# A change to a kernel

A Trainium2 kernel in raw Bass. Each change is traced through the code before it is run; then its result is given, and at the end why.

## The inputs

From the reference program:

~~~python
kernel_name = 'mk_conv_preact_d4_conv_nchw64_r2_c9aec5'
~~~

The reference program's inputs, by name, type and shape:

~~~text
x: float32 [4, 32, 96, 96]
L0_conv_w_qkv: float32 [96, 32]
L0_conv_rel_h: float32 [1, 14, 1, 4]
L0_conv_rel_w: float32 [1, 1, 14, 4]
L1_conv_W_ih: float32 [512, 32]
L1_conv_W_hh: float32 [512, 128]
L1_conv_b_ih: float32 [512]
L1_conv_b_hh: float32 [512]
L1_conv_W_lin: float32 [32, 128]
L1_conv_b_lin: float32 [32]
L2_conv_p_w: float32 [18, 32, 3, 3]
L2_conv_p_b: float32 [18]
L2_conv_m_w: float32 [9, 32, 3, 3]
L2_conv_m_b: float32 [9]
L2_conv_conv_w: float32 [32, 32, 3, 3]
L3_conv_M: float32 [8, 8]
~~~

## The kernel

This version passes the check below. Parts that the changes do not touch are left out, as marked.

~~~python
from contextlib import ExitStack
import concourse.bass as bass
from concourse import mybir
F32 = mybir.dt.float32
BF16 = mybir.dt.bfloat16
I32 = mybir.dt.int32
U32 = mybir.dt.uint32
ALU = mybir.AluOpType
ACT = mybir.ActivationFunctionType
AX = mybir.AxisListType
P = 128
B, C, H, W = 4, 32, 96, 96
HALO = 3
XROWS = HALO + H + 21
GN_EPS = 1e-5
XPARTS = 3
STATS = 24
def instance_stats(eng, x_rows, stats, mean_var, sem, loaded):
    flat = x_rows.rearrange("p h w -> p (h w)")
    n = H * W // 512
    for i in range(n):
        if i % (n // len(loaded)) == 0:
            eng.wait_ge(loaded[i // (n // len(loaded))], 16)
        eng.bn_stats(stats[:, 6 * i:6 * i + 6], flat[:, 512 * i:512 * (i + 1)]).then_inc(sem, 1)
    eng.wait_ge(sem, n)
    eng.bn_aggr(mean_var, stats[:, 0:6 * n]).then_inc(sem, 1)
    return n + 1
def known_stats(eng, pieces, mean_var, sem):
    eng.bn_aggr(mean_var, pieces[:, :]).then_inc(sem, 1)
    return 1
def is_first(i):
    return isinstance(i, int) and i == 0
def wait_apart(eng, sem, value, passed):
    eng.wait_ge(sem, value)
    eng.sem_inc(passed, 1)
BLOCK = 8
WIN = BLOCK + 2 * HALO
HEADS = 4
D = C // HEADS
NB = 6
KEYS = WIN * WIN
HKEYS = KEYS // 2
QS = BLOCK * BLOCK
NHB = H // BLOCK
SCOLS = NB * BLOCK + 2 * HALO
NTERM = 6
ROWS = NTERM * 2 * D
NFILL = 6
MISC = 13
def halo_attention_layer(nc, x_in, x, w_q, w_k, w_v, rel, head_mask, head_rows, identity, k_parts, q_parts,
                         stats_out):
    ctx = ExitStack()
    with ctx:
        def sb(name, shape, dt=F32):
            return ctx.enter_context(nc.sbuf_tensor("l0_" + name, shape, dt))
        def sem(name):
            return ctx.enter_context(nc.semaphore("l0_" + name))
# ... lines 58 to 68 left out
        ident = sb("ident", [P, P])
# ... lines 70 to 84 left out
        def ps(name):
            return ctx.enter_context(nc.psum_tensor("l0_" + name, [P, 512], F32))
        s_ps = [ps(f"s{i}") for i in range(2)]
        st_ps = [ctx.enter_context(nc.psum_tensor(f"l0_st{i}", [P, 1024], F32)) for i in range(2)]
# ... lines 89 to 94 left out
        pool_passed = sem("pool_passed")
# ... lines 96 to 129 left out
        EARLY = 13
        LOADS = 2
        STORES = 6
        USES = ([("q", 0), ("k", 0), ("k", 1)], [("k", 2), ("o", 0)], [("o", 1), ("v", 0)], [("v", 1), ("v", 2)])
        K_TERMS = (slice(0, 3), slice(3, 5), slice(5, 6))
        Q_TERMS = (slice(0, 3), slice(3, 5), slice(5, 6))
        x_img = x[:, HALO:HALO + H, :]
        def use_number(G, b, s):
            order = [u for u in (0, 1, "max", 2) if u == "max" or u < len(USES[b])]
            return G * MISC + (EARLY + sum(1 + len(USES[a]) for a in range(b)) + order.index(s))
        def last_use(b, s):
            b, s = (b, s - 1) if s else ((b - 1) % B, 2)
            return (b, s, *USES[b][s]) if s < len(USES[b]) else None
        block = ctx.enter_context(nc.Block())
        @block.sync
        def _(sp):
# ... lines 146 to 156 left out
            def store_k(G, half, i):
                sp.wait_ge(k_split, 3 * G + i + 1)
                terms = K_TERMS[i]
                sp.dma_start(k_parts[half, :, terms, :],
                             kp[:, i].rearrange("p b n -> p (b n)").unsqueeze(1).to_broadcast(
                                 [P, terms.stop - terms.start, NB * KEYS])).then_inc(parts_stored, 16)
            def store_q(G, half):
                sp.wait_ge(q_split, G + 1)
                for terms in Q_TERMS:
                    sp.dma_start(q_parts[half, :, terms, :],
                                 qp[:, 0:terms.stop - terms.start].rearrange("p i b s q -> p i (b s q)")).then_inc(parts_stored, 16)
            def load_stacks(G, half, load, used):
                wait_apart(sp, parts_stored, 16 * STORES * (G + 1), sp_passed)
                if used is not None:
                    sp.wait_ge(st_done, used)
                rows = slice(P // 2 * load, P // 2 * (load + 1))
                for stacks, parts in ((kst[0:ROWS, half, load].rearrange("p b a k n -> p (b a) (k n)"), k_parts),
                                      (qst[0:ROWS, half, load].rearrange("p b a k s q -> p (b a) (k s q)"), q_parts)):
                    sp.dma_start(stacks, parts[half, rows].rearrange("(g r) t n -> (r t) g n", r=2 * D)).then_inc(
                        stacked[half][load], 16)
            def place_maxima(U, par, half, b):
                sp.wait_ge(m_split, 2 * U + 2)
                for i in range(2):
                    sp.dma_start(qst[ROWS + i:ROWS + i + 1, half, b // 2, b % 2],
                                 mparts[0:2 * NB, par, i, :]).then_inc(m_placed[b], 16)
# ... lines 182 to 190 left out
            with sp.Fori(0, NHB) as hb:
                for half in range(2):
                    G = hb * 2 + half
                    for b in range(B):
                        U = G * B + b
# ... lines 196 to 214 left out
        def _(pool):
# ... lines 216 to 226 left out
            def windows(G, half):
                wait_apart(pool, strip_ready, G + 1, pool_passed)
                for blk in range(NB):
                    ins = pool.tensor_copy(xwin[:, half, blk, :].rearrange("p (i j) -> p i j", j=WIN),
                                           strip[:, half, :, BLOCK * blk:BLOCK * blk + WIN])
                ins.then_inc(win_ready, 1)
            def splits(G):
                if not is_first(G):
                    pool.wait_ge(parts_stored, 16 * STORES * G)
                wait_apart(pool, k32_ready, 3 * G + 3, pool_passed)
                pool.tensor_copy(kp[:, 0], k32[:, :, :]).then_inc(k_split, 1)
                pool.wait_ge(q_part, 2 * G + 1)
# ... lines 239 to 251 left out
            def add_attention(hb, G, half, i):
                if i == 0:
                    pool.wait_ge(strip_ready, G + 4 - half)
                pool.wait_ge(recip_done, 2 * G + i + 3)
                pool.tensor_tensor(sums_in[:, i, 0, :], sums_in[:, i, 0, :], sums_in[:, i, 1, :], ALU.mult).then_inc(quot_done, 1)
                pool.wait_ge(quot_done, 2 * G + i + 1)
                rows = x_img[:, bass.ds(hb * BLOCK + i * (BLOCK // 2), BLOCK // 2), NB * BLOCK * half:NB * BLOCK * (half + 1)]
                pool.tensor_tensor(rows, sums_in[:, i, 0, :].rearrange("p (i c) -> p i c", i=BLOCK // 2), rows,
                                   ALU.add).then_inc(x_added, 1)
                pool.wait_ge(x_added, 2 * G + i + 4)
            def body(hb, first=False):
                for half in range(2):
                    G = hb * 2 + half
                    splits(G + 2)
                    if not (first and half == 0):
                        for i in range(2):
                            add_attention(hb - (1 - half), G - 1, 1 - half, i)
                    pool.wait_ge(misc_done, use_number(G, 3, 1) + 1)
                    windows(G + 3, 1 - half)
# ... lines 271 to 276 left out
        def _(act):
# ... lines 278 to 283 left out
            def part_k(G):
                act.wait_ge(k_rest, G + 1)
                act.activation(kp[:, 1], k32[:, :, :], ACT.Copy).then_inc(k_split, 1)
            def part_q(G, i):
                if i == 0:
                    if not is_first(G):
                        act.wait_ge(parts_stored, 16 * STORES * G)
                    act.wait_ge(q32_ready, 2 * G + 2)
                else:
                    act.wait_ge(q_rest, G + 1)
                act.activation(qp[:, i], q32[:, :, :, :], ACT.Copy).then_inc(q_part, 1)
            def read_q(G, n):
                act.wait_ge(misc_done, n + 1)
                if not is_first(G):
                    act.wait_ge(q_split, G)
                for slot in range(2):
                    ins = act.activation(q32[:, :, slot, :], misc_ps[:, 0:NB * QS].rearrange("p (k q) -> p k q", q=QS),
                                         ACT.Copy, scale=hmask[:, slot:slot + 1])
                    ins.then_inc(q32_ready, 1)
                act.wait_ge(q32_ready, 2 * G + 2)
                act.sem_inc(misc_read, 1)
            def read_v(G, half, i, n):
                act.wait_ge(misc_done, n + 1)
                act.wait_ge(fills_set, 4)
                if not isinstance(G, int):
                    act.wait_ge(pv_done, G * 12 - 11)
                act.activation(v[:, half, 4 * i:4 * i + 4, :, :, 0:D].rearrange("p t b h d -> p t (b h) d"),
                               misc_ps[0:HKEYS, :].rearrange("p (t m d) -> p t m d", t=4, d=D), ACT.Copy).then_inc(v_ready, 1)
                act.wait_ge(v_ready, 3 * G + i + 1)
                act.sem_inc(misc_read, 1)
            def read_o(G, i, n):
                act.wait_ge(misc_done, n + 1)
                act.wait_ge(x_added, 2 * G + 1)
                act.activation(sums_in[:, i].rearrange("p k n -> p (k n)"), misc_ps[:, 0:NB * QS], ACT.Copy).then_inc(sums_in_done, 1)
                act.wait_ge(sums_in_done, 2 * G + i + 1)
                act.sem_inc(misc_read, 1)
            def exps(st, slot):
                act.wait_ge(st_done, st + 2)
                act.wait_ge(pv_done, st)
                act.activation(pt[:, slot].rearrange("p k a c n -> p (k a c n)"), st_ps[slot][0:HKEYS, :], ACT.Exp).then_inc(exp_done, 1)
# ... lines 324 to 333 left out
            PART_AT = {(0, 2): ("q", 0), (2, 1): ("q", 1), (2, 2): ("k", 1)}
            with act.Fori(0, NHB) as hb:
                for half in range(2):
                    G = hb * 2 + half
# ... lines 338 to 354 left out
        def _(dve):
# ... lines 356 to 361 left out
            dve.scalar_tensor_tensor(out=shift[:, :], in0=mv[:, 0:1], scalar=-1.0, in1=rstd[:, :],
                                     op0=ALU.mult, op1=ALU.mult).then_inc(pads_mean, 1)
            dve.wait_ge(x_pads_zero, 2)
            for rows in (slice(0, HALO), slice(HALO + H, XROWS)):
                dve.tensor_scalar(x[:, rows, :], x[:, rows, :], 0.0, mv[:, 0:1], ALU.mult, ALU.add).then_inc(pads_mean, 1)
            dve.wait_ge(consts_in, 16 * 16)
            dve.sem_inc(s_read, 2)
# ... lines 369 to 371 left out
            def load(hb, half):
                to, of = (slice(HALO, SCOLS), slice(0, SCOLS - HALO)) if half == 0 else \
                         (slice(0, SCOLS - HALO), slice(W - (SCOLS - HALO), W))
                dve.tensor_scalar(strip[:, half, :, to], x[:, bass.ds(hb * BLOCK, WIN), of], rstd[:, 0:1], shift[:, 0:1],
                                  ALU.mult, ALU.add).then_inc(strip_ready, 1)
            def read_k(G, i, n):
                dve.wait_ge(misc_done, n + 1)
                if i == 0 and not is_first(G):
                    dve.wait_ge(k_split, 3 * G)
                dve.tensor_tensor(k32[:, 2 * i:2 * i + 2, :], misc_ps[:, 0:2 * KEYS].rearrange("p (k n) -> p k n", n=KEYS),
                                  relb[:, :, :].rearrange("p i j -> p (i j)").unsqueeze(1).to_broadcast([P, 2, KEYS]),
                                  ALU.add).then_inc(k32_ready, 1)
                dve.wait_ge(k32_ready, 3 * G + i + 1)
                dve.sem_inc(misc_read, 1)
            def row_stats(hb):
                dve.wait_ge(x_added, 4 * hb + 7)
                for i in range(2):
                    rows = x_img[:, bass.ds(hb * BLOCK + i * (BLOCK // 2), BLOCK // 2), :]
                    dve.bn_stats(stats_out[:, bass.ds((hb * 2 + i) * 6, 6)],
                                 rows.rearrange("p h w -> p (h w)")).then_inc(rows_counted, 1)
            def row_max(U, par, j):
                f = U * NFILL + j
                dve.wait_ge(s_filled, f + 1)
                dve.tensor_reduce(mx[:, par, j // 3, 2 * (j % 3):2 * (j % 3) + 2],
                                  s_ps[j % 2][:, 0:2 * KEYS].rearrange("p (k n) -> p k n", n=KEYS), AX.X, ALU.max).then_inc(s_read, 1)
            def split_max(U, par, n, b_last, placed):
                dve.wait_ge(misc_done, n + 1)
                if placed is not None:
                    dve.wait_ge(m_placed[b_last], placed)
                src = misc_ps[0:2 * NB, 0:P]
                dve.tensor_scalar(mparts[:, par, 0, :], src, -1.0, None, ALU.mult).then_inc(m_split, 1)
                dve.wait_ge(m_split, 2 * U + 1)
                dve.scalar_tensor_tensor(out=mparts[:, par, 1, :], in0=src, scalar=-1.0, in1=mparts[:, par, 0, :],
                                         op0=ALU.mult, op1=ALU.subtract).then_inc(m_split, 1)
                dve.wait_ge(m_split, 2 * U + 2)
                dve.sem_inc(misc_read, 1)
            def read_sums(G, U, half, b):
                dve.wait_ge(misc_done, G * MISC + EARLY)
                dve.wait_ge(pv_done, U * 3 + 4)
                dve.tensor_copy(osb[:, half, b, :].rearrange("p (i k j) -> p k i j", i=BLOCK, j=BLOCK),
                                pv_ps[:, 0:NB * QS].rearrange("p (k i j) -> p k i j", i=BLOCK, j=BLOCK)).then_inc(pv_read, 1)
            def invert_sums(G, i):
                dve.wait_ge(sums_in_done, 2 * G + i + 1)
                dve.reciprocal(sums_in[:, i, 1, :], sums_in[:, i, 1, :]).then_inc(recip_done, 1)
# ... lines 416 to 431 left out
            INVERT_AT = {(2, 0): 0, (3, 0): 1}
            def body(hb, first=False):
                for half in range(2):
                    G = hb * 2 + half
                    for b in range(B):
                        U = G * B + b
# ... lines 438 to 463 left out
        def _(pe):
# ... lines 465 to 469 left out
            def use(kind, half, i, n):
# ... lines 471 to 476 left out
                elif kind == "o":
                    N = BLOCK * NB * BLOCK // 2
# ... lines 479 to 487 left out
                else:
                    for blk in range(NB):
                        mm = pe.matmul(misc_ps[:, QS * blk:QS * (blk + 1)], wq[:, :],
                                       strip[:, half, HALO:HALO + BLOCK, HALO + BLOCK * blk:HALO + BLOCK * (blk + 1)],
                                       start=True, stop=True)
                mm.then_inc(misc_done, 1)
            def maxima(U, par, n):
                pe.wait_ge(misc_read, n + 1)
                pe.wait_ge(s_read, U * NFILL + NFILL + 2)
                pe.transpose(misc_ps[0:2 * NB, 0:P], mx[:, par].rearrange("p a k -> p (a k)"), ident[:, :]).then_inc(misc_done, 1)
            def fill(U, half, b, j, uses):
                if j == 0 and b % 2 == 0:
                    pe.wait_ge(stacked[half][b // 2], 16 * LOADS * uses)
                f = U * NFILL + j
                pe.wait_ge(s_read, f + 1)
                for k in range(2):
                    blk = 2 * (j % 3) + k
                    mm = pe.matmul(s_ps[j % 2][:, KEYS * k:KEYS * (k + 1)],
                                   qst[0:ROWS, half, b // 2, b % 2, j // 3, blk].rearrange("p s q -> p (s q)"),
                                   kst[0:ROWS, half, b // 2, b % 2, j // 3, blk, :], start=True, stop=True)
                mm.then_inc(s_filled, 1)
            def turned_scores(st, slot, half, b, s, placed):
                if placed is not None:
                    pe.wait_ge(m_placed[b], placed)
                pe.wait_ge(exp_done, st)
                for k in range(2):
                    blk = 2 * s + k
                    for pair in range(2):
                        for chunk in range(2):
                            at = 512 * k + P * (2 * pair + chunk)
                            mm = pe.matmul(st_ps[slot][0:HKEYS, at:at + P],
                                           kst[0:ROWS + 2, half, b // 2, b % 2, pair, blk, HKEYS * chunk:HKEYS * (chunk + 1)],
                                           qst[0:ROWS + 2, half, b // 2, b % 2, pair, blk].rearrange("p s q -> p (s q)"), start=True, stop=True)
                mm.then_inc(st_done, 1)
            def sums(G, U, half, b, s, slot):
                if s == 0:
# ... lines 524 to 526 left out
                for k in range(2):
                    blk = 2 * s + k
                    for chunk in range(2):
                        for h in range(HEADS):
                            mm = pe.matmul(pv_ps[32 * h:32 * h + 2 * D, QS * blk:QS * (blk + 1)],
                                           v[:, half, 2 * blk + chunk, b, h, :],
                                           pt[:, slot, k, h // 2, chunk, QS * (h % 2):QS * (h % 2 + 1)],
                                           start=(chunk == 0), stop=(chunk == 1))
                mm.then_inc(pv_done, 1)
            for half in range(2):
                pe.wait_ge(strip_ready, half + 1)
# ... lines 538 to 550 left out
            with pe.Fori(0, NHB) as hb:
                for half in range(2):
                    G = hb * 2 + half
                    for b in range(B):
                        U = G * B + b
# ... lines 556 to 583 left out
def lstm_layer(nc, x, w_ih_rep, w_hh_t, bias_ih, bias_hh, w_lin_t, b_lin_rep, stats_in, stats_out):
    HID = 128
    STEPS = 4
    CHUNKS = ((0, 8), (8, 24), (24, 48), (48, 72), (72, 96))
    CHUNK = max(b - a for a, b in CHUNKS)
    NCH = len(CHUNKS)
    ctx = ExitStack()
    with ctx:
        def sb(name, shape, dt=F32):
            return ctx.enter_context(nc.sbuf_tensor("l1_" + name, shape, dt))
        def sem(name):
            return ctx.enter_context(nc.semaphore("l1_" + name))
# ... lines 596 to 617 left out
        gates_ps = [ctx.enter_context(nc.psum_tensor(f"l1_g{i}", [P, 512], F32)) for i in range(6)]
        lin_ps = [ctx.enter_context(nc.psum_tensor(f"l1_l{i}", [P, 512], F32)) for i in range(2)]
# ... lines 620 to 640 left out
        SLICE = [0, 2, 1, 3]
        FUNC = [ACT.Sigmoid, ACT.Tanh, ACT.Sigmoid, ACT.Sigmoid]
        x_img = x[:, HALO:HALO + H, :]
        def gate_ps(c, g):
            return gates_ps[3 * c + max(g - 1, 0)][:, (g == 1) * 2 * H:((g == 1) + 1) * 2 * H]
# ... lines 646 to 651 left out
            def copied(k):
                sp.wait_ge(stacked[k], 16 * 16)
                sp.sem_inc(xs_ready, (CHUNKS[k][1] - CHUNKS[k][0]) // (2 * STEPS))
# ... lines 655 to 668 left out
            def then(ins):
                nonlocal n
                ins.then_inc(pool_step, 1)
                n += 1
                pool.wait_ge(pool_step, n)
# ... lines 674 to 712 left out
            def gates(i, c):
                for g in range(4):
                    act.wait_ge(gates_done[c], 4 * i + max(g + 1, 2))
                    if g == 0:
                        act.wait_ge(hid_done[c], i + 1)
                    act.activation(gate[:, c, g, :], gate_ps(c, g), FUNC[g],
                                   bias=bias[:, SLICE[g]:SLICE[g] + 1]).then_inc(gates_act[c], 1)
            def cells(i, c):
                act.wait_ge(cell_done[c], i + 1)
                act.activation(tcell[:, c, :], cell[:, c, :], ACT.Tanh).then_inc(tanh_done[c], 1)
# ... lines 723 to 728 left out
        def _(dve):
# ... lines 730 to 736 left out
            part0, part1, part2 = (part[:, 0, i, 0:CHUNKS[0][1]] for i in range(3))
            dve.tensor_scalar(y, xt[:, 0:CHUNKS[0][1], :], mv[:, 0:1], rstd[:, 0:1], ALU.subtract, ALU.mult).then_inc(dve_prep, 1)
            dve.wait_ge(part_cast, 1)
            dve.tensor_tensor(y, y, part0, ALU.subtract).then_inc(dve_prep, 1)
# ... lines 741 to 744 left out
            def cell_ops(i, c):
                dve.wait_ge(gates_act[c], 4 * i + 6)
                dve.tensor_tensor(prod[:, c, 0], gate[:, c, 0], gate[:, c, 1], ALU.mult).then_inc(prods_done[c], 1)
                dve.wait_ge(gates_act[c], 4 * i + 7)
                dve.tensor_tensor(prod[:, c, 1], gate[:, c, 2], cell[:, c], ALU.mult).then_inc(prods_done[c], 1)
                dve.wait_ge(prods_done[c], 2 * i + 2)
                dve.tensor_tensor(cell[:, c], prod[:, c, 0], prod[:, c, 1], ALU.add).then_inc(cell_done[c], 1)
            def hid_ops(i, c, s):
                dve.wait_ge(gates_act[c], 4 * i + 8)
                dve.wait_ge(tanh_done[c], i + 1)
                dve.tensor_tensor(hid[:, c, (s + 1) % 2], gate[:, c, 3], tcell[:, c], ALU.mult).then_inc(hid_done[c], 1)
            def add_linear(group, j):
                dve.wait_ge(lin_done, 2 * STEPS * (group + 1))
                cols = x_img[:, :, bass.ds(group * STEPS, STEPS)]
                ps = lin_ps[j][:, 0:STEPS * H].rearrange("p (t f) -> p f t", f=H)
                dve.scalar_tensor_tensor(out=cols, in0=ps, scalar=blin[:, 0:1], in1=cols,
                                         op0=ALU.add, op1=ALU.add).then_inc(lin_added, 1)
            def column_stats(group):
                dve.wait_ge(lin_added, group + 3)
                dve.bn_stats(stats_out[:, bass.ds(group * 6, 6)],
                             x_img[:, :, bass.ds(group * STEPS, STEPS)]).then_inc(columns_counted, 1)
            def body(k, first=False):
                for j in range(2):
                    group = k * 2 + j
                    for s in range(STEPS):
                        for c in range(2):
                            cell_ops(group * STEPS + s, c)
                            hid_ops(group * STEPS + s, c, s)
                        if s == 1 and not (first and j == 0):
                            add_linear(group - 1, 1 - j)
                        if s == 2 and not (first and j == 0):
                            column_stats(group - 1)
# ... lines 777 to 783 left out
        def _(pe):
            pe.wait_ge(w_split, 1)
            pe.wait_ge(state_zero, 2)
            def step_gates(i, c, s):
                xin = xs[:, 2 * c:2 * c + 2, bass.ds(i, 1), :]
                for g in range(4):
                    w = slice(HID * SLICE[g], HID * (SLICE[g] + 1))
                    if g != 1:
                        pe.wait_ge(gates_act[c], 4 * i + max(g + 1, 2))
                    pe.matmul(gate_ps(c, g), wa[:, w], xin, start=True, stop=False)
                    pe.matmul(gate_ps(c, g), wb[:, w], xin, start=False, stop=False)
                    if g == 0:
                        pe.wait_ge(hid_done[c], i + 1)
                    pe.matmul(gate_ps(c, g), whh[:, w], hid[:, c, s % 2], start=False, stop=True).then_inc(gates_done[c], 1)
            def linear(i, c, s, j):
                pe.wait_ge(hid_done[c], i + 2)
                for b in (2 * c, 2 * c + 1):
                    mm = pe.matmul(lin_ps[j][32 * b:32 * b + 32, s * H:(s + 1) * H], wlin[:, :],
                                   hid[:, c, (s + 1) % 2, (b % 2) * H:(b % 2 + 1) * H], start=True, stop=True)
                mm.then_inc(lin_done, 1)
            def body(k, first=False):
                pe.wait_ge(xs_ready, k + 1)
# ... lines 806 to 825 left out
NTAP = 9
PADW = W + 2
NOFF = 2 * NTAP
NOUT = NOFF + NTAP
GROUP = 4
TILEW = 32
NCOL = W // TILEW
NGROUP = H // GROUP
NPREP = NGROUP + 2
NTILE = NPREP * NCOL
TABROWS = GROUP * NPREP
TABLE = TABROWS * PADW * B
def deformable_layer(nc, x, conv_w, pix_bias, pix_base, group_step, batch_base, identity, out_w, table,
                     stats_in, stats_out):
    ROWS = GROUP + 2
    SW = PADW + 1
    TURNS = GROUP + 1
    HALF = GROUP // 2
    COPIES = GROUP
    STEPS = 14
    PREP = 3
    ctx = ExitStack()
    with ctx:
        def sb(name, shape, dt=F32):
            return ctx.enter_context(nc.sbuf_tensor("l2_" + name, shape, dt))
        def sem(name):
            return ctx.enter_context(nc.semaphore("l2_" + name))
# ... lines 853 to 857 left out
        ident = sb("ident", [P, P])
# ... lines 859 to 871 left out
        gt = sb("gt", [P, NCOL, B, NOFF])
        frac = sb("frac", [P, NCOL, B, NOFF])
        rest = sb("rest", [P, NCOL, B, NOFF])
        mask = sb("mask", [P, NCOL, B, NTAP])
        mx0 = sb("mx0", [P, NCOL, B, NTAP])
        mx1 = sb("mx1", [P, NCOL, B, NTAP])
        idxf = sb("idxf", [P, NCOL, B, NTAP])
        index = sb("index", [P, NTILE, B * NTAP], I32)
        weight = sb("weight", [P, NTILE, B, NTAP, 4])
        tidx = sb("tidx", [P, NCOL, B * NTAP], I32)
        RING = B
        got = sb("got", [P, RING, NTAP, 4 * C])
        red = sb("red", [P, 2, NTAP, 2 * C])
        samp = sb("samp", [P, 2, NTAP, C])
        sampt = sb("sampt", [3 * C, 2, 3, P])
        def ps(name):
            return ctx.enter_context(nc.psum_tensor("l2_" + name, [P, 512], F32))
        off_ps = ps("off")
        offt_ps = ps("offt")
        tab_ps = [ps(f"tab{i}") for i in range(2)]
        samp_ps = [ps(f"samp{i}") for i in range(2)]
        out_ps = [ps("out0"), ps("out1"), tab_ps[0]]
        turn_ps = [*tab_ps, *samp_ps, out_ps[0]]
        ident_in = sem("ident_in")
        consts_in = sem("consts_in")
        cw_zero = sem("cw_zero")
        pool_passed = sem("pool_passed")
# ... lines 899 to 904 left out
        off_done = sem("off_done")
        off_out = sem("off_out")
        offt_done = sem("offt_done")
        raw_done = sem("raw_done")
        mask_done = sem("mask_done")
        chain = sem("chain")
        tab_turned = sem("tab_turned")
        tab_copied = [sem(f"tab_copied{i}") for i in range(2)]
        tab_stored = [[sem(f"tab_stored{i}{h}") for h in range(2)] for i in range(2)]
        tidx_ready = sem("tidx_ready")
        gathered = [sem(f"gathered{i}") for i in range(RING)]
        weighted = sem("weighted")
        reduced = sem("reduced")
        summed = sem("summed")
        x_added = sem("x_added")
        rows_counted = sem("rows_counted")
        samp_turned = sem("samp_turned")
        sampt_ready = sem("sampt_ready")
        convolved = sem("convolved")
        x_img = x[:, HALO:HALO + H, :]
        x_pad = x[:, HALO - 1:XROWS, :]
        PREPARED = NPREP + 1
        def turns(engine):
            found, copies = {}, 0
            for r in range(engine, TURNS, 2):
                copies += (r > 0) + (r < GROUP)
                found[r] = copies
            return found
        def table_rows(eng, g2, g, j, engine, copy):
            started = 0
            for r in turns(engine):
                for above in (1, 0):
                    if 0 <= r - above < GROUP:
                        if (r - above) // HALF >= started:
                            eng.wait_ge(tab_stored[j][started], 16 * (g2 + 1))
                            started += 1
                        src = turn_ps[r][0:PADW, 0:2 * P].rearrange("p (s b c) -> p b s c", s=2, b=B)
                        half = slice(2 * C, 4 * C) if above else slice(0, 2 * C)
                        copy(tab[:, j, r - above, :, half].rearrange("p b (s c) -> p b s c", s=2), src,
                             TURNS * (g + 1) + r + 1).then_inc(tab_copied[engine], 1)
        block = ctx.enter_context(nc.Block())
        @block.sync
        def _(sp):
            sp.dma_start(ident[:, :], identity).then_inc(ident_in, 16)
            sp.wait_ge(cw_zero, 1)
            for b in range(B):
# ... lines 951 to 957 left out
            def store_table(g, j):
                for h in range(2):
                    for engine in range(2):
                        sp.wait_ge(tab_copied[engine], COPIES * (g + 1) + (h + 1) * COPIES // 2)
                    sp.dma_start(table.rearrange("(r s b) k -> s r (b k)", s=PADW, b=B)[:, bass.ds(g * GROUP + HALF * h, HALF), :],
                                 tab[:, j, HALF * h:HALF * (h + 1)].rearrange("s r b k -> s r (b k)")).then_inc(tab_stored[j][h], 16)
# ... lines 964 to 967 left out
        def _(pool):
            pool.memset(cw[:, :, :], 0.0).then_inc(cw_zero, 1)
            pool.memset(eps[:, :], GN_EPS).then_inc(eps_set, 1)
            pool.memset(strip[:, :, :, :], 0.0).then_inc(pads_zero, 1)
            for j in range(2):
                for h in range(2):
                    pool.wait_ge(tab_stored[j][h], 16 * (NPREP // 2 + 1))
            with pool.Fori(0, NGROUP) as g:
                for c in range(NCOL):
                    t = g * NCOL + c
                    wait_apart(pool, tidx_ready, t + 1, pool_passed)
                    for b in range(B):
                        wait_apart(pool, reduced, t * B + b + 1, pool_passed)
                        for n in range(NTAP):
                            at = tidx[:, c, b * NTAP + n:b * NTAP + n + 1].bitcast(U32)
                            pool.indirect_dma_start(
                                out=got[:, b, n, :], out_offset=None, in_=table,
                                in_offset=bass.IndirectOffsetOnAxis(ap=at, axis=0)).then_inc(gathered[b], 16)
        @block.scalar
        def _(act):
            act.wait_ge(eps_set, 1)
            act.wait_ge(dve_prep, 1)
            act.activation(std[:, :], mv[:, 1:2], ACT.Sqrt, bias=eps[:, :]).then_inc(std_ready, 1)
            act.wait_ge(dve_prep, PREP)
            act.wait_ge(pads_zero, 1)
# ... lines 993 to 999 left out
            def prepare(g, j):
                if not is_first(g):
                    act.wait_ge(tab_turned, TURNS * g)
                act.activation(strip[:, j, :, 1:1 + W], x_pad[:, bass.ds(g * GROUP, ROWS), :], ACT.Identity,
                               bias=shift[:, 0:1], scale=rstd[:, 0:1]).then_inc(strip_ready, 1)
            def copy(out, src, turned):
                act.wait_ge(tab_turned, turned)
                return act.activation(out, src, ACT.Copy)
            def prepare_again(g):
                if not is_first(g):
                    act.wait_ge(off_done, g)
                act.activation(strip[:, 0, :, 1:1 + W], x_pad[:, bass.ds(g * GROUP, ROWS), :], ACT.Identity,
                               bias=shift[:, 0:1], scale=rstd[:, 0:1]).then_inc(strip_ready, 1)
            def offsets(g):
                act.wait_ge(off_done, g + 1)
                act.wait_ge(offt_done, g + 1)
                act.activation(ot[:, :, :], off_ps[0:B * NOUT, 0:NCOL * P].rearrange("p (c n) -> p c n", n=P),
                               ACT.Copy).then_inc(off_out, 1)
            def masks(g):
                act.wait_ge(raw_done, g + 2)
                act.wait_ge(chain, STEPS * g + 1)
                act.activation(mask[:, :, :, :], raw[:, :, :, NOFF:NOUT], ACT.Sigmoid).then_inc(mask_done, 1)
# ... lines 1022 to 1026 left out
                    table_rows(act, g2, g, j, 0, copy)
            act.wait_ge(tab_turned, TURNS * (NPREP + 1))
            act.wait_ge(strip_ready, PREPARED)
            for g in range(2):
                prepare_again(g)
                offsets(g)
                masks(g)
            with act.Fori(0, NGROUP) as g:
                prepare_again(g + 2)
                for c in range(NCOL):
                    for b in range(B):
                        u = (g * NCOL + c) * B + b
                        act.wait_ge(samp_turned, u + 1)
                        act.wait_ge(convolved, u + 1)
                        act.activation(sampt[:, b % 2, :, :], samp_ps[b % 2][0:3 * C, 0:3 * P].rearrange("p (g n) -> p g n", g=3),
                                       ACT.Copy).then_inc(sampt_ready, 1)
                    if c == 0:
                        offsets(g + 2)
                    if c == 1:
                        masks(g + 2)
        @block.vector
        def _(dve):
            n = known_stats(dve, stats_in, mv[:, :], dve_prep)
            dve.wait_ge(std_ready, 1)
            dve.reciprocal(rstd[:, :], std[:, :]).then_inc(dve_prep, 1)
            dve.wait_ge(dve_prep, n + 1)
            dve.scalar_tensor_tensor(out=shift[:, :], in0=mv[:, 0:1], scalar=-1.0, in1=rstd[:, :],
                                     op0=ALU.mult, op1=ALU.mult).then_inc(dve_prep, 1)
            dve.tensor_scalar(x[:, 0:HALO, :], x[:, 0:HALO, :], 0.0, mv[:, 0:1], ALU.mult, ALU.add).then_inc(pads_mean, 1)
            dve.tensor_scalar(x[:, HALO + H:XROWS, :], x[:, HALO + H:XROWS, :], 0.0, mv[:, 0:1],
                              ALU.mult, ALU.add).then_inc(pads_mean, 1)
            dve.sem_inc(raw_done, 1)
            dve.sem_inc(chain, 1)
            def both(one):
                return one.unsqueeze(2).to_broadcast([P, NCOL, B, one.shape[2]])
            def group_math(g):
                start = g * STEPS + 1
                k = 0
                def step(ins):
                    nonlocal k
                    ins.then_inc(chain, 1)
                    k += 1
                    dve.wait_ge(chain, start + k)
                dve.wait_ge(offt_done, g + 2)
                turned = offt_ps[:, 0:NCOL * P].rearrange("p (c n) -> p c n", n=P)[:, :, 0:B * NOUT].rearrange(
                    "p c (b o) -> p c b o", b=B)
                bias = pbias[:, :].unsqueeze(1).unsqueeze(1).to_broadcast([P, NCOL, B, NOUT])
                dve.tensor_tensor(raw[:, :, :, :], turned, bias, ALU.add).then_inc(raw_done, 1)
                dve.wait_ge(raw_done, g + 2)
                step(dve.tensor_tensor(pos[:, :, :, :], raw[:, :, :, 0:NOFF], both(base[:, :, :]), ALU.add))
                step(dve.tensor_scalar(pos[:, :, :, :], pos[:, :, :, :], 0.0, float(PADW - 1), ALU.max, ALU.min))
                step(dve.tensor_copy(posi[:, :, :, :], pos[:, :, :, :]))
                step(dve.tensor_copy(flo[:, :, :, :], posi[:, :, :, :]))
                step(dve.tensor_tensor(gt[:, :, :, :], flo[:, :, :, :], pos[:, :, :, :], ALU.is_gt))
                step(dve.tensor_tensor(flo[:, :, :, :], flo[:, :, :, :], gt[:, :, :, :], ALU.subtract))
                step(dve.tensor_tensor(frac[:, :, :, :], pos[:, :, :, :], flo[:, :, :, :], ALU.subtract))
                step(dve.tensor_scalar(rest[:, :, :, :], frac[:, :, :, :], -1.0, 1.0, ALU.mult, ALU.add))
                step(dve.scalar_tensor_tensor(out=idxf[:, :, :, :], in0=flo[:, :, :, 0:NTAP], scalar=float(PADW),
                                              in1=flo[:, :, :, NTAP:NOFF], op0=ALU.mult, op1=ALU.add))
                for c in range(NCOL):
                    ins = dve.scalar_tensor_tensor(
                        out=index[:, bass.ds(g * NCOL + c, 1), :].rearrange("p o (b n) -> p (o b) n", b=B), in0=idxf[:, c],
                        scalar=float(B), in1=bbase[:, :, :], op0=ALU.mult, op1=ALU.add)
                step(ins)
                dve.wait_ge(mask_done, g + 1)
                step(dve.tensor_tensor(mx0[:, :, :, :], mask[:, :, :, :], rest[:, :, :, 0:NTAP], ALU.mult))
                step(dve.tensor_tensor(mx1[:, :, :, :], mask[:, :, :, :], frac[:, :, :, 0:NTAP], ALU.mult))
                for q, (mx, fy) in enumerate(((mx0, rest), (mx0, frac), (mx1, rest), (mx1, frac))):
                    for c in range(NCOL):
                        ins = dve.tensor_tensor(weight[:, bass.ds(g * NCOL + c, 1), :, :, q].rearrange("p o b n -> p (o b) n"),
                                                mx[:, c], fy[:, c, :, NTAP:NOFF], ALU.mult)
                step(ins)
                step(dve.tensor_tensor(base[:, :, :], base[:, :, :], step4[:, :, :], ALU.add))
                assert k == STEPS
            def copy(out, src, turned):
                dve.wait_ge(tab_turned, turned)
                return dve.tensor_copy(out, src)
            with dve.Fori(0, NPREP // 2) as g2:
                for j in range(2):
                    table_rows(dve, g2, g2 * 2 + j, j, 1, copy)
            dve.wait_ge(consts_in, 16 * 9)
            group_math(0)
            dve.sem_inc(reduced, RING)
            def tile_index(t, c):
                dve.tensor_copy(tidx[:, c, :], index[:, bass.ds(t, 1), :].rearrange("p o n -> p (o n)")).then_inc(tidx_ready, 1)
            def unit(t, c, b):
                u = t * B + b
                dve.wait_ge(gathered[b], 16 * NTAP * (t + 1))
                corners = got[:, b, :, :].rearrange("p n (k c) -> p (n k) c", c=C)
                w = weight[:, bass.ds(t, 1), b, :, :].rearrange("p o n k -> p (o n k)").unsqueeze(2).to_broadcast([P, NTAP * 4, C])
                dve.tensor_tensor(corners, corners, w, ALU.mult).then_inc(weighted, 1)
                dve.wait_ge(weighted, u + 1)
                dve.tensor_tensor(red[:, b % 2], got[:, b, :, 0:2 * C], got[:, b, :, 2 * C:4 * C], ALU.add).then_inc(reduced, 1)
                dve.wait_ge(reduced, u + 1 + RING)
                dve.tensor_tensor(samp[:, b % 2], red[:, b % 2, :, 0:C], red[:, b % 2, :, C:2 * C], ALU.add).then_inc(summed, 1)
            tile_index(0, 0)
            group_math(1)
            with dve.Fori(0, NGROUP) as g:
                for c in range(NCOL):
                    t = g * NCOL + c
                    tile_index(t + 1, (c + 1) % NCOL)
                    for b in range(B):
                        if b >= 2:
                            dve.wait_ge(samp_turned, t * B + b - 1)
                        unit(t, c, b)
                    dve.wait_ge(convolved, t * B + B + 2)
                    dve.wait_ge(strip_ready, PREPARED + 2 + g)
                    rows = x_img[:, bass.ds(g * GROUP, GROUP), TILEW * c:TILEW * (c + 1)]
                    dve.tensor_tensor(rows, out_ps[c][:, 0:P].rearrange("p (h w) -> p h w", w=TILEW), rows,
                                      ALU.add).then_inc(x_added, 1)
                    if c == 1:
                        group_math(g + 2)
                dve.wait_ge(x_added, g * NCOL + NCOL)
                dve.bn_stats(stats_out[:, bass.ds(g * 6, 6)],
                             x_img[:, bass.ds(g * GROUP, GROUP), :].rearrange("p h w -> p (h w)")).then_inc(rows_counted, 1)
        @block.tensor
        def _(pe):
# ... lines 1144 to 1147 left out
            def turn_rows(g, j):
                pe.wait_ge(strip_ready, g + 1)
                for r in range(TURNS):
                    pe.wait_ge(tab_copied[r % 2], COPIES * g + turns(r % 2)[r])
                    for s in range(2):
                        mm = pe.transpose(turn_ps[r][0:PADW, P * s:P * (s + 1)], strip[:, j, r, s:s + PADW], ident[:, :])
                    mm.then_inc(tab_turned, 1)
            def offsets(g):
                pe.wait_ge(strip_ready, PREPARED + 1 + g)
                pe.wait_ge(off_out, g + 1)
                dst = off_ps[0:B * NOUT, 0:NCOL * P]
                for tap in range(NTAP):
                    dy, dx = tap // 3, tap % 3
                    src = strip[:, 0, dy:dy + GROUP, dx:dx + W].rearrange("p h (c w) -> p c h w", w=TILEW)
                    mm = pe.matmul(dst, cw[:, tap, :], src, start=(tap == 0), stop=(tap == NTAP - 1))
                mm.then_inc(off_done, 1)
            def turn_offsets(g):
                pe.wait_ge(off_out, g + 2)
                pe.wait_ge(raw_done, g + 1)
                for c in range(NCOL):
                    mm = pe.transpose(offt_ps[:, P * c:P * c + B * NOUT], ot[:, c, :], ident[0:B * NOUT, 0:B * NOUT])
                mm.then_inc(offt_done, 1)
            with pe.Fori(0, NPREP // 2) as g2:
                for j in range(2):
                    turn_rows(g2 * 2 + j, j)
            pe.wait_ge(consts_in, 16 * 9)
            for g in range(2):
                offsets(g)
                turn_offsets(g)
            for engine in range(2):
                pe.wait_ge(tab_copied[engine], COPIES * (NPREP + 1))
            pe.sem_inc(convolved, 2)
            with pe.Fori(0, NGROUP) as g:
                offsets(g + 2)
                for c in range(NCOL):
                    t = g * NCOL + c
                    for b in range(B):
                        u = t * B + b
                        pe.wait_ge(summed, u + 1)
                        for q in range(3):
                            mm = pe.transpose(samp_ps[b % 2][0:3 * C, P * q:P * (q + 1)],
                                              samp[:, b % 2, 3 * q:3 * q + 3, :].rearrange("p n c -> p (n c)"), ident[:, :])
                        mm.then_inc(samp_turned, 1)
                        pe.wait_ge(sampt_ready, u + 1)
                        for q in range(3):
                            mm = pe.matmul(out_ps[c][C * b:C * (b + 1), 0:P], wout[:, q, :], sampt[:, b % 2, q, :],
                                           start=(q == 0), stop=(q == 2))
                        mm.then_inc(convolved, 1)
                    if c == 0:
                        turn_offsets(g + 2)
def block_transform_layer(nc, x, m_left, m_right, same_block, identity, out, stats_in):
    BS = 8
    PAIR = 2 * BS
    NPAIR = W // PAIR
    NROW = H // BS
    FIRST = 4
    PREP = 3 + 2
    ctx = ExitStack()
    with ctx:
        def sb(name, shape, dt=F32):
            return ctx.enter_context(nc.sbuf_tensor("l3_" + name, shape, dt))
        def sem(name):
            return ctx.enter_context(nc.semaphore("l3_" + name))
# ... lines 1211 to 1219 left out
        ident = sb("ident", [P, P])
        xr = sb("xr", [P, 2, NPAIR, P])
        xt = sb("xt", [P, 2, NPAIR, P])
        t_ps = [[ctx.enter_context(nc.psum_tensor(f"l3_t{j}{i}", [P, 512], F32)) for i in range(2)] for j in range(2)]
        o_ps = [[ctx.enter_context(nc.psum_tensor(f"l3_o{j}{i}", [P, 512], F32)) for i in range(2)] for j in range(2)]
# ... lines 1225 to 1237 left out
        HALVES = ((0, FIRST), (FIRST, NPAIR))
        block = ctx.enter_context(nc.Block())
        @block.sync
        def _(sp):
            for dst, src in ((ml, m_left), (mr, m_right), (same, same_block), (ident, identity)):
                sp.dma_start(dst[:, :], src).then_inc(consts_in, 16)
            with sp.Fori(0, NROW) as r:
                sp.wait_ge(row_added, 2 * r + 6)
                sp.dma_start(out_rows[:, bass.ds(r * BS, BS), :], x_img[:, bass.ds(r * BS, BS), :]).then_inc(stored, 16)
            sp.wait_ge(stored, 16 * NROW)
        @block.gpsimd
        def _(pool):
            pool.memset(eps[:, :], GN_EPS).then_inc(eps_set, 1)
# ... lines 1251 to 1256 left out
            def normalise(r, j):
                act.wait_ge(row_turned, r + 1)
                rows = x_below[:, bass.ds(r * BS, BS), :].rearrange("p h (c w) -> p c h w", w=PAIR)
                act.activation(xr[:, j].rearrange("p c (h w) -> p c h w", w=PAIR), rows, ACT.Identity, bias=shift[:, 0:1],
                               scale=rstd[:, 0:1]).then_inc(row_normed, 1)
            def evacuate(r, j):
                act.wait_ge(row_turned, r + 3)
                act.wait_ge(row_multiplied, r + 1)
                for i, (a, b) in enumerate(HALVES):
                    act.activation(xt[:, j, a:b, :], t_ps[j][i][:, 0:P * (b - a)].rearrange("p (c n) -> p c n", n=P),
                                   ACT.Copy).then_inc(turned_out, 1)
# ... lines 1268 to 1275 left out
        def _(dve):
            n = known_stats(dve, stats_in, mv[:, :], dve_prep)
            def then(ins):
                nonlocal n
                ins.then_inc(dve_prep, 1)
                n += 1
                dve.wait_ge(dve_prep, n)
# ... lines 1283 to 1290 left out
            dve.sem_inc(row_added, 4)
            def add(r, j):
                dve.wait_ge(row_multiplied, r + 3)
                for i, (a, b) in enumerate(HALVES):
                    rows = x_img[:, bass.ds(r * BS, BS), PAIR * a:PAIR * b].rearrange("p h (c w) -> p c h w", w=PAIR)
                    ps = o_ps[j][i][:, 0:P * (b - a)].rearrange("p (c h w) -> p c h w", h=BS, w=PAIR)
                    dve.wait_ge(row_normed, r + 1)
                    dve.tensor_tensor(rows, ps, rows, ALU.add).then_inc(row_added, 1)
            with dve.Fori(0, NROW // 2) as pair:
                r = pair * 2
# ... lines 1301 to 1303 left out
        def _(pe):
# ... lines 1305 to 1309 left out
            def turn(r, j):
                pe.wait_ge(row_normed, r + 1)
                pe.wait_ge(turned_out, 2 * r + 2)
                for c in range(NPAIR):
                    i = c // FIRST
                    mm = pe.transpose(t_ps[j][i][:, P * (c - FIRST * i):P * (c - FIRST * i + 1)],
                                      xr[:, j, c, :], ident[:, :])
                mm.then_inc(row_turned, 1)
            def multiply(r, j):
                pe.wait_ge(turned_out, 2 * r + 6)
                pe.wait_ge(row_added, 2 * r + 2)
                for c in range(NPAIR):
                    i = c // FIRST
                    mm = pe.matmul(o_ps[j][i][:, P * (c - FIRST * i):P * (c - FIRST * i + 1)],
                                   xt[:, j, c, :], kron[:, :], start=True, stop=True)
                mm.then_inc(row_multiplied, 1)
            turn(0, 0)
            with pe.Fori(0, NROW // 2) as pair:
# ... lines 1328 to 1332 left out
def network(nc, x_in, l0, l1, l2, l3, out):
    table = nc.dram_tensor("sample_table", [TABLE, 4 * C], F32, kind="Internal").ap()
    k_parts = nc.dram_tensor("k_parts", [2, P, NTERM, NB * KEYS], BF16, kind="Internal").ap()
    q_parts = nc.dram_tensor("q_parts", [2, P, NTERM, NB * 2 * QS], BF16, kind="Internal").ap()
    with ExitStack() as ctx:
        x = ctx.enter_context(nc.sbuf_tensor("x", [P, XROWS, W], F32))
        counted = [ctx.enter_context(nc.sbuf_tensor(f"counted{i}", [P, 6 * STATS], F32)) for i in range(3)]
        halo_attention_layer(nc, x_in, x, *l0, k_parts, q_parts, counted[0])
        lstm_layer(nc, x, *l1, counted[0], counted[1])
        deformable_layer(nc, x, *l2, table, counted[1], counted[2])
        block_transform_layer(nc, x, *l3, out, counted[2])
def kernel(**inputs):
# ... lines 1345 to 1350 left out
    def put(name, array):
        array = np.ascontiguousarray(array)
        arrays[name] = array
        return nc.dram_tensor(name, array.shape, mybir.dt.from_np(array.dtype), kind="ExternalInput").ap()
# ... lines 1355 to 1365 left out
    l0 = [put("w_q", w_qkv[0:C].T), put("w_k", w_qkv[C:2 * C].T), put("w_v", w_qkv[2 * C:3 * C].T),
          put("rel", np.tile(rel, (P // D, 1))), put("head_mask", head_mask),
          put("head_rows", head_rows.reshape(P, 2 * C)), identity]
    hid = a["L1_conv_W_hh"].shape[1]
    l1 = [put("w_ih", np.tile(a["L1_conv_W_ih"].T, (B, 1))), put("w_hh", a["L1_conv_W_hh"].T),
          put("b_ih", a["L1_conv_b_ih"].reshape(4, hid).T), put("b_hh", a["L1_conv_b_hh"].reshape(4, hid).T),
          put("w_lin", a["L1_conv_W_lin"].T), put("b_lin", np.tile(a["L1_conv_b_lin"], B)[:, None])]
# ... lines 1373 to 1392 left out
    out = nc.dram_tensor("out", list(a["x"].shape), F32, kind="ExternalOutput").ap()
# ... lines 1394 to 1397 left out
~~~

## The check

Each version is built for the chip and then run in the instruction-level simulator with its race detector on. The run must end, and the outputs must be finite and agree with the reference within bounds. A version can fail by a data race, a semaphore race, a deadlock, NaN or inf, wrong values, a read of memory that it has not written, or a refusal by the build. The simulator fills memory that was never written with NaN and refuses most reads of bytes that still belong to an earlier tile.

## Change 1, to the kernel above

~~~diff
--- before.py
+++ after.py
@@ -881,8 +881,7 @@
         tidx = sb("tidx", [P, NCOL, B * NTAP], I32)
         RING = B
         got = sb("got", [P, RING, NTAP, 4 * C])
-        red = sb("red", [P, 2, NTAP, 2 * C])
-        samp = sb("samp", [P, 2, NTAP, C])
+        prods = sb("prods", [P, 2, 4, NTAP, C])
         sampt = sb("sampt", [3 * C, 2, 3, P])
         def ps(name):
             return ctx.enter_context(nc.psum_tensor("l2_" + name, [P, 512], F32))
@@ -914,8 +913,6 @@
         tidx_ready = sem("tidx_ready")
         gathered = [sem(f"gathered{i}") for i in range(RING)]
         weighted = sem("weighted")
-        reduced = sem("reduced")
-        summed = sem("summed")
         x_added = sem("x_added")
         rows_counted = sem("rows_counted")
         samp_turned = sem("samp_turned")
@@ -977,7 +974,7 @@
                     t = g * NCOL + c
                     wait_apart(pool, tidx_ready, t + 1, pool_passed)
                     for b in range(B):
-                        wait_apart(pool, reduced, t * B + b + 1, pool_passed)
+                        wait_apart(pool, weighted, t * B + b + 1, pool_passed)
                         for n in range(NTAP):
                             at = tidx[:, c, b * NTAP + n:b * NTAP + n + 1].bitcast(U32)
                             pool.indirect_dma_start(
@@ -1036,7 +1033,7 @@
                 for c in range(NCOL):
                     for b in range(B):
                         u = (g * NCOL + c) * B + b
-                        act.wait_ge(samp_turned, u + 1)
+                        act.wait_ge(samp_turned, u + 3)
                         act.wait_ge(convolved, u + 1)
                         act.activation(sampt[:, b % 2, :, :], samp_ps[b % 2][0:3 * C, 0:3 * P].rearrange("p (g n) -> p g n", g=3),
                                        ACT.Copy).then_inc(sampt_ready, 1)
@@ -1106,19 +1103,16 @@
                     table_rows(dve, g2, g2 * 2 + j, j, 1, copy)
             dve.wait_ge(consts_in, 16 * 9)
             group_math(0)
-            dve.sem_inc(reduced, RING)
+            dve.sem_inc(weighted, RING)
             def tile_index(t, c):
                 dve.tensor_copy(tidx[:, c, :], index[:, bass.ds(t, 1), :].rearrange("p o n -> p (o n)")).then_inc(tidx_ready, 1)
             def unit(t, c, b):
                 u = t * B + b
                 dve.wait_ge(gathered[b], 16 * NTAP * (t + 1))
-                corners = got[:, b, :, :].rearrange("p n (k c) -> p (n k) c", c=C)
-                w = weight[:, bass.ds(t, 1), b, :, :].rearrange("p o n k -> p (o n k)").unsqueeze(2).to_broadcast([P, NTAP * 4, C])
-                dve.tensor_tensor(corners, corners, w, ALU.mult).then_inc(weighted, 1)
-                dve.wait_ge(weighted, u + 1)
-                dve.tensor_tensor(red[:, b % 2], got[:, b, :, 0:2 * C], got[:, b, :, 2 * C:4 * C], ALU.add).then_inc(reduced, 1)
-                dve.wait_ge(reduced, u + 1 + RING)
-                dve.tensor_tensor(samp[:, b % 2], red[:, b % 2, :, 0:C], red[:, b % 2, :, C:2 * C], ALU.add).then_inc(summed, 1)
+                w = weight[:, bass.ds(t, 1), b, :, :].rearrange("p o n k -> p (o n) k").unsqueeze(3).to_broadcast([P, NTAP, 4, C])
+                dve.wait_ge(samp_turned, u + 1)
+                dve.tensor_tensor(prods[:, b % 2].rearrange("p k n c -> p n k c"), got[:, b].rearrange("p n (k c) -> p n k c", c=C),
+                                  w, ALU.mult).then_inc(weighted, 1)
             tile_index(0, 0)
             group_math(1)
             with dve.Fori(0, NGROUP) as g:
@@ -1126,8 +1120,6 @@
                     t = g * NCOL + c
                     tile_index(t + 1, (c + 1) % NCOL)
                     for b in range(B):
-                        if b >= 2:
-                            dve.wait_ge(samp_turned, t * B + b - 1)
                         unit(t, c, b)
                     dve.wait_ge(convolved, t * B + B + 2)
                     dve.wait_ge(strip_ready, PREPARED + 2 + g)
@@ -1177,16 +1169,19 @@
             for engine in range(2):
                 pe.wait_ge(tab_copied[engine], COPIES * (NPREP + 1))
             pe.sem_inc(convolved, 2)
+            pe.sem_inc(samp_turned, 2)
             with pe.Fori(0, NGROUP) as g:
                 offsets(g + 2)
                 for c in range(NCOL):
                     t = g * NCOL + c
                     for b in range(B):
                         u = t * B + b
-                        pe.wait_ge(summed, u + 1)
+                        pe.wait_ge(weighted, u + 1 + RING)
                         for q in range(3):
-                            mm = pe.transpose(samp_ps[b % 2][0:3 * C, P * q:P * (q + 1)],
-                                              samp[:, b % 2, 3 * q:3 * q + 3, :].rearrange("p n c -> p (n c)"), ident[:, :])
+                            for k in range(4):
+                                mm = pe.matmul(samp_ps[b % 2][0:3 * C, P * q:P * (q + 1)],
+                                               prods[:, b % 2, k, 3 * q:3 * q + 3, :].rearrange("p n c -> p (n c)"), ident[:, :],
+                                               start=(k == 0), stop=(k == 3))
                         mm.then_inc(samp_turned, 1)
                         pe.wait_ge(sampt_ready, u + 1)
                         for q in range(3):
~~~

### Trace

1. The diff, in order.
   - SBUF: `red` and `samp` go; `prods` [P, 2, 4, NTAP, C] F32 arrives.
   - Semaphores `reduced` and `summed` go.
   - Pool: the gate on ring slot `b` of `got` moves from `reduced` to `weighted`, same value.
   - ACT: the `samp_turned` wait goes from u + 1 to u + 3 (`samp_ps`, `sampt`).
   - DVE preamble: `sem_inc(reduced, RING)` becomes `sem_inc(weighted, RING)`.
   - DVE `unit`: multiply plus two adds become one multiply into `prods`, with a `samp_turned` wait.
   - DVE loop: the `if b >= 2` wait goes.
   - PE: `sem_inc(samp_turned, 2)` is added; the wait becomes `weighted` u + 1 + RING; each transpose becomes four accumulating matmuls against `ident`.

2. Space. `prods` takes 2·4·9·32·4 = 9216 bytes per partition. `red` gave back 2·9·64·4 = 4608 and `samp` 2·9·32·4 = 2304. Growth is 2304 bytes. The large printed tensors of this layer are `weight` 78·4·9·4·4 = 44928, `got` 18432, `index` 11232 and `x` 46080. Some allocations are left out, so the total cannot be formed; growth is small.

3. Does the pool's gate still protect `got`? `wait_apart(pool, weighted, t * B + b + 1, pool_passed)`, with 4 credits from `dve.sem_inc(weighted, RING)`.
   - u = 0 to 3 wait for 1 to 4, which the credits meet; the slots are unread.
   - u = 4 waits for 5, so multiply 0 is complete. That multiply is now the only reader of `got[:, 0]`.
   - u = 287 waits for 288 = 4 + 284, so units 0 to 283 are done, and unit 283 held slot 3.

   The old second reader of `got`, the add into `red`, is gone, so releasing the slot at the multiply is early enough. The increment rides on the multiply itself, which is the completion signal the Trainium skill's PSUM page asks for.

4. Can the credit on `weighted` race with the unit increments? The credit and every unit increment come from DVE, with `group_math(1)` and its many `chain` waits between them. Unit increments come from one engine's queue, which the TensorE page gives as strict FIFO. Waiters are Pool and PE with exact counts: value 4 + n always means the first n multiplies. No other engine increments `weighted` in the printed lines, so each wait has one meaning.

5. Does PE read finished products? `pe.wait_ge(weighted, u + 1 + RING)`: u = 0 needs 5, which is multiply 0; u = 100 needs 105; u = 287 needs 292, the final value. Credits alone give only 4, so PE cannot read unwritten `prods`. The multiply covers all of `prods[:, b % 2]`: 4·9·32 elements, and the matmul reads k = 0..3, q = 0..2 of the same half. Since B = 4 is even, b % 2 equals u % 2.

6. Is `prods[b % 2]` free when DVE rewrites it? `dve.wait_ge(samp_turned, u + 1)`, with 2 PE credits.
   - u = 0 and 1 need 1 and 2: credits.
   - u = 2 needs 3: the matmuls of unit 0 are complete.
   - u = 286 needs 287 = 2 + 285: unit 284 is included.

   `mm.then_inc(samp_turned, 1)` sits on the last of twelve matmuls, and the TensorE page states that matmuls complete in program order, so the eleven before it are done too. The removed wait required t·B + b − 1 = u − 1, the same unit without credits; the new wait also covers b = 0 and 1.

7. ACT: `samp_turned >= u + 3` is 2 + (u + 1), the transposed sum of unit u. A value of u + 1 left unshifted would have read too early; it was shifted. Its other wait, `convolved >= u + 1`, keeps its own 2 credits and means unit u − 2 has left `sampt[b % 2]`. Before PE refills `samp_ps[b % 2]` for unit u, it has passed `sampt_ready >= u` in the previous trip, so ACT has finished with units up to u − 1. PE and ACT cannot meet in that bank.

8. Does the PE credit arrive, or is there a cycle? `pe.sem_inc(samp_turned, 2)` follows `turn_offsets(1)` and the `tab_copied` waits. `turn_offsets(1)` needs `raw_done >= 2`: one from DVE's preamble and one from `group_math(0)`, before any unit. `group_math(1)` needs `offt_done` and `mask_done`, also reached before the units (the initial count of `offt_done` is in left-out lines and unchanged). Then unit 0 waits for gathers, whose `weighted` credits and `tile_index(0, 0)` precede it. DVE unit 2 needs PE unit 0, which needs only DVE unit 0, ACT and `offsets(2)`; DVE can run two units ahead. At a tile's end `convolved >= t * B + B + 2` counts four PE units whose multiplies are already issued. No cycle appears.

9. Could the credit mix with matmul increments of `samp_turned`? Both come from PE; the credit is issued before any of those matmuls, and `weighted` at 5 stands between. The first matmul increment comes after it.

10. Is the new multiply legal? Output view "p n k c" has free counts 9, 4, 32 with steps 32, 288, 1. Input `got[:, b]` has steps 128, 32, 1. The weight view is [P, 9, 4] broadcast to [P, 9, 4, 32], steps 4, 1, 0. Three free dims are the suspicion, since the Trainium skill names the layout as three 3-D patterns. In this code `both(base[:, :, :])` already gives `tensor_tensor` steps 18, 0, 1, which cannot be merged, and the vector-axis weight view here folds to 36 by 32. Partition is separate and steps one row. All operands are F32 SBUF starting at partition 0, so no quadrant mismatch arises.

11. Values. Corner k of tap n is multiplied by `weight[..., n, k]`, the same pairing as "p (n k) c" before. `got[..., 0:2C]` plus `2C:4C`, then halves, summed k = 0 to 3; the PE now sums the same four. A matmul computes lhsT.T @ rhs: `prods` [128, 96] against `ident` [128, 128] gives [96, 128], the transpose. The order of addition changes only rounding.

12. Accumulation. Per q, `start=(k == 0)` clears the written bits of the bank in the three quadrants, not data. q = 0 closes at k = 3 before q = 1 starts, so clearing q = 0's bits harms nothing; columns 128q to 128q + 127 are disjoint and total 384 of 512. Are stale bits a danger? The first matmul overwrites its own columns, and k = 1 to 3 add on the same 96 partitions.

13. Neighbours of the removed adds. Their self-waits on `weighted` and `reduced` ordered reads that no longer exist. `weight[t]` was settled by `step` waits. Reuse of `out_ps[c]` one group later is ordered through the group-end `x_added` wait and then later `weighted` increments. `tidx` slots are rewritten only after `gathered` of older tiles. No printed line still names `red`, `samp`, `reduced` or `summed`.

14. Weighing. Every changed count includes its credit on the side of each waiter, and no fault was met. The riskiest new access is the DVE overwrite of `prods[:, b % 2]` while PE may be reading it; `dve.wait_ge(samp_turned, u + 1)` with two credits closes it. The forecast is that the version passes; residual doubt lies in the left-out lines and the builder's view of the new access patterns.

Verdict before the run: it passes the check (chance of passing: 91 in 100).

### Result

The version passed the check. It also gave the right result on a Trainium2 chip.

## Why change 1 passed

A near version deadlocked:

~~~text
DeadlockException: Deadlock detected!
simulate(): machine quiescent with 40 timeline(s) still parked — deadlock:
  Core 0: PL waits for DVE, DVE waits for PL.
  The program has branches, so an instruction said to be still to come may never run.
  Core 0: PL is stuck at I-5226 (EventSemaphore, just before kernel.py:980): l2_weigh
~~~

From that version to this one:

~~~diff
--- before.py
+++ after.py
@@ -1104,4 +1104,5 @@
             dve.wait_ge(consts_in, 16 * 9)
             group_math(0)
+            dve.sem_inc(weighted, RING)
             def tile_index(t, c):
                 dve.tensor_copy(tidx[:, c, :], index[:, bass.ds(t, 1), :].rearrange("p o n -> p (o n)")).then_inc(tidx_ready, 1)
~~~

The near version breaks at the start of the gather ring. Before its first gather the pool runs `wait_apart(pool, weighted, t * B + b + 1, pool_passed)`, which at t = 0, b = 0 asks for 1. The only increment other than the credit is on the multiply in `unit`, and unit 0 first runs `dve.wait_ge(gathered[b], 16 * NTAP * (t + 1))`, which asks for 144 from the nine gathers behind that pool wait. `dve.sem_inc(weighted, RING)`, ahead of unit 0 in DVE's program, supplies 4, so slots 0 to 3 fill without a multiply; u = 4 then asks for 5, meaning multiply 0 has read slot 0.

The near version differs only by that line. Its message has `PL waits for DVE, DVE waits for PL`, with the pool stuck at I-5226 on a name cut to `l2_weigh`, likely `l2_weighted` at this wait. In the kernel before the change the same credit stood on `reduced`.

The credit also shifts the other waiter: PE's `u + 1 + RING` asks for 5 at u = 0, so credits alone never release it. The two `samp_turned` credits are matched by `u + 1` on DVE and `u + 3` on ACT. The rule comes from the code: a gate that an unread ring must pass needs initial credit, unless its first waits are skipped, and every wait on that semaphore must count the credit.

The trace in hindsight. The forecast was right. Step 8 decided the startup: it put the `weighted` credits and `tile_index(0, 0)` before unit 0's wait for gathers, and step 3 counted those 4 credits against the pool's waits of 1 to 4. Steps 5 to 7 gave the shifted counts of the other waiters. Step 14 named the overwrite of `prods` as riskiest; that access is closed as stated, while the near run shows the ring credit as the tested weak point.



Step 8 rested on left-out lines for the starting count of `offt_done`, and step 2 left the space total unformed. The result settles both, along with the access patterns of step 10: the build accepted them, and the chip gave the right result.

To carry over. When a change moves a ring's release gate to another semaphore, check that the initial credit moves with it ahead of the first consumer wait, and that every other waiter on that semaphore counts the credit.
